# Graph network: attention layers, edge messages, then neighbour aggregation

A Trainium2 kernel in raw Bass, and a series of changes to it. Each change is traced through the code, then its result is given.

The kernel handles 3125 nodes as 25 tiles of 125 and walks each tile's incoming edges in chunks of 8 neighbour slots. In each of four attention layers the GpSimd engine gathers neighbour rows into two halves of `rows`, the vector engine makes scores with a running maximum, the scalar engine takes Exp, and the vector engine weights the rows into `prod`. The tensor engine sums `prod` into `acc_ps` and one-hot sender counts into `cnt_ps` with identity matmuls; the projection of a finished tile, `tile_rest`, runs during the next tile, or after the tile loop for a layer's last tile. An edge-message stage and neighbour aggregation follow. Counting semaphores order the engines, and drains or semaphore round trips order dependent vector instructions.

## The inputs

The reference program's inputs, by name, type and shape:

~~~text
x: float32 [3125, 64]
src: int32 [100000]
dst: int32 [100000]
edge_attr_64: float32 [100000, 64]
L0_gnn_Ws: float32 [4, 64, 256]
L0_gnn_attn_l: float32 [4, 4, 64]
L0_gnn_attn_r: float32 [4, 4, 64]
L0_gnn_gat_bias: float32 [4, 256]
L0_gnn_h_bias: float32 [64]
L1_gnn_msg_W1: float32 [192, 128]
L1_gnn_msg_b1: float32 [128]
L1_gnn_msg_W2: float32 [128, 64]
L1_gnn_msg_b2: float32 [64]
L1_gnn_node_W1: float32 [128, 128]
L1_gnn_node_b1: float32 [128]
L1_gnn_node_W2: float32 [128, 64]
L1_gnn_node_b2: float32 [64]
L1_gnn_ln_scale: float32 [64]
L1_gnn_ln_offset: float32 [64]
L2_gnn_Wl: float32 [3, 64, 64]
L2_gnn_Wr: float32 [3, 64, 64]
L2_gnn_b: float32 [3, 64]
L2_gnn_gamma: float32 [3, 64]
L2_gnn_beta: float32 [3, 64]
L2_gnn_Wp: float32 [64, 192]
L2_gnn_bp: float32 [64]
L3_gnn_W: float32 [64, 64]
L3_gnn_b: float32 [64]
~~~

## The kernel

This version passes the check below. Parts that the changes do not touch are left out, as marked.

~~~python
from contextlib import ExitStack
import numpy as np
import concourse.bass as bass
from concourse import mybir
from concourse.alu_op_type import AluOpType as ALU
f32 = mybir.dt.float32
bf16 = mybir.dt.bfloat16
f16 = mybir.dt.float16
i32 = mybir.dt.int32
ACT = mybir.ActivationFunctionType
AX = mybir.AxisListType
N, E, D = 3125, 100000, 64
P = 125
T = N // P
GT = 5
NG = T // GT
ROWLEN = P
NROW = E // ROWLEN
HALF = NROW // 2
BLK = 4
NBLK = E // BLK
CH = 8
BPC = CH // BLK
HEADS = 4
L0, L2 = 4, 3
HID = 128
KEYCAP = 4095
KEYMUL = 4096
FAR = -1.0e30
MAXG = E // CH + (E // P) // CH + 3 * T + 2
AW = HEADS * (D + 1)
ROW0 = D + 1 + HEADS + 1
WIN = 784
WT, WP = 7, 112
BANK = 512
EXACT = 2048
RING = 5
PASSES = L2 + 1
def build(nc, x_in, src_in, dst_in, attr_in, W0, al0, ar0, gb0, hb0, mW1, mb1, mW2, mb2, nW1, nb1,
          nW2, nb2, lnS, lnO, Wl2, Wr2, b2_, gam2, bet2, Wp2, bp2, W3, b3, out):
    ctx = ExitStack()
    with ctx:
        def sb(name, shape, dt=f32):
            return ctx.enter_context(nc.sbuf_tensor(name, shape, dt))
        def pb(name, shape):
            return ctx.enter_context(nc.psum_tensor(name, shape, f32))
        def sem(name):
            return ctx.enter_context(nc.semaphore(name))
        def dram(name, shape, dt=f32):
            return nc.dram_tensor(name, shape, dt, kind="Internal").ap()
# ... lines 51 to 53 left out
        rec_d = dram("rec_d", [MAXG, P, CH + BPC], i32)
        tab0_d = dram("tab0_d", [N + 1, ROW0])
        tab1_d = dram("tab1_d", [N + 1, HID + 1])
        tab2_d = dram("tab2_d", [N + 1, D])
        hist_d = dram("hist_d", [64 * 64, 1])
        cnt_d = dram("cnt_d", [L0 * WIN, N], f16)
        invd_d = dram("invd_d", [N])
        ident = sb("ident", [128, 128])
        ones = sb("ones", [1, 128])
        tail_end = sb("tail_end", [1, 1], i32)
# ... lines 64 to 70 left out
        padrow = sb("padrow", [1, HID + 1 + HEADS + 1])
        ident16 = sb("ident16", [128, 128], f16)
        zeros16 = sb("zeros16", [P, BANK], f16)
        dense_i = sb("dense_i", [1, 1], i32)
        arena = sb("arena", [128, 23620])
        at = {"first": 0, "sums": 0}
        def share(part, parts, shape, dt=f32):
            words = int(np.prod(shape)) if dt in (f32, i32) else (int(np.prod(shape)) + 1) // 2
            lo = at[part]
            at[part] = lo + words
            assert at[part] <= 23620, (part, at[part])
            v = arena[0:parts, lo:lo + words]
            v = v if dt == f32 else v.bitcast(dt)[:, 0:int(np.prod(shape))]
            names = ["a", "b", "c"][:len(shape)]
            if len(shape) > 1:
                v = v.rearrange(f"p ({' '.join(names)}) -> p {' '.join(names)}", **dict(zip(names, shape)))
            return v
# ... lines 88 to 164 left out
        OHC = NROW // T
# ... lines 166 to 202 left out
        WL = sb("WL", [D, L0 + 1, 2 * HEADS])
# ... lines 204 to 208 left out
        def bank(b, parts=128, n=1):
            return ps[0:parts, b * BANK:(b + n) * BANK]
# ... lines 211 to 269 left out
        s_rows = sem("rows_ready")
        s_free = sem("rows_free")
        s_z = sem("scores_ready")
        s_p = sem("probs_ready")
        s_u = sem("tile_sums_ready")
        s_uTp = sem("sums_transposed")
# ... lines 276 to 304 left out
        s_pre = sem("node_parts_staged")
        s_hidp = sem("hidden_made")
        s_hid = sem("hidden_rectified")
        s_msg = sem("messages_made")
        s_msgu = sem("messages_used")
        s_oh = sem("one_hots_made")
        s_hist = sem("counts_made")
        s_histo = sem("counts_summed")
        s_histst = sem("counts_stored")
        s_deg = sem("counts_gathered")
        s_srcc = sem("senders_loaded")
        s_out = sem("output_ready")
        s_own = sem("tile_begun")
        s_ones = sem("one_hots_of_chunk_made")
        s_prod = sem("weighted_rows_made")
        s_accp = sem("weighted_rows_summed")
        s_cnt = sem("window_counted")
        s_cntu = sem("one_hots_used")
        s_cb = sem("counts_copied")
        s_ctTp = sem("window_counts_transposed")
        s_ctT = sem("window_transpose_copied")
        s_cntst = sem("window_counts_stored")
        s_dense = sem("count_bound_made")
        s_invd = sem("inverse_degrees_made")
        s_invst = sem("inverse_degrees_stored")
        s_invb = sem("inverse_degrees_spread")
        s_parts = sem("feature_parts_made")
        s_ring = [sem(f"counts_landed{i}") for i in range(RING)]
        s_ringf = sem("counts_tile_used")
        s_aggp = sem("sums_in_psum")
        s_aggT = sem("sums_copied")
# ... lines 336 to 345 left out
        MAXC = MAXG - 1
        def wait_reg(eng, sem_, value):
            eng.wait_ge(sem_, value).then_inc(s_gate, 1)
        def is_dense(eng):
            return eng.value_load(dense_i[0:1, 0:1], min_val=0, max_val=1)
        def chunk_range(eng, t):
            lo = eng.value_load(cs_i[0:1, bass.ds(t, 1)], min_val=0, max_val=MAXC)
            hi = eng.value_load(cs_i[0:1, bass.ds(t + 1, 1)], min_val=1, max_val=MAXC)
            return lo, hi
        def chunk_count(eng):
            return eng.value_load(cs_i[0:1, T:T + 1], min_val=2, max_val=MAXC)
        block = ctx.enter_context(nc.Block())
        @block.sync
        def _(eng):
            with nc.allow_non_contiguous_dma("the receivers of every 125th edge, and node records"):
                eng.dma_start(firsts_i[:, :], dst_in.rearrange("(k m) -> m k", m=ROWLEN)[0:1, :])\
                   .then_inc(s_first, 16)
                for l in range(L0):
                    eng.dma_start(W0k[:, l, :, :], W0[l].rearrange("k (h d) -> k h d", h=HEADS)).then_inc(s_w0, 16)
                    for hh in range(2):
                        eng.dma_start(W0s[hh * D:(hh + 1) * D, l, :, :],
                                      W0[l].rearrange("k (a b d) -> k b a d", a=2, b=2)[:, hh]).then_inc(s_w0, 16)
                eng.dma_start(alr[:, 0, :, :, :], al0.unsqueeze(0).to_broadcast([D, L0, HEADS, D])).then_inc(s_w0, 16)
                eng.dma_start(alr[:, 1, :, :, :], ar0.unsqueeze(0).to_broadcast([D, L0, HEADS, D])).then_inc(s_w0, 16)
# ... lines 370 to 420 left out
                def load_index(c, b):
                    eng.dma_start(idx[:, b, :], rec_d[bass.ds(c, 1)].rearrange("o p c -> (o p) c"))\
                       .then_inc(s_idx[b], 16)
                def relay_pass(k, landed, per_chunk):
                    with eng.Fori(0, pairs) as n:
                        following = eng.snap((n + 1) % pairs)
                        for b in range(2):
                            eng.wait_ge(landed[b], (k * pairs + n + 1) * 16 * per_chunk).then_inc(s_rows, 1)
                            load_index(following * 2 + b, b)
# ... lines 430 to 450 left out
        def _(eng):
# ... lines 452 to 500 left out
            def scatter_table(table, width, k):
                for t in range(T):
                    eng.indirect_dma_start(out=table, out_offset=bass.IndirectOffsetOnAxis(ap=perm[:, t:t + 1], axis=0),
                                           in_=tab[:, t, 0:width], in_offset=None).then_inc(s_tabst, 16)
                wait_reg(eng, s_tabst, (k + 1) * 16 * T)
            attr_blocks = attr_in.rearrange("(k m) d -> k (m d)", m=BLK)
            def gather_pass(k, table, width, landed, edges=False):
                with eng.Fori(0, pairs) as n:
                    for b in range(2):
                        eng.wait_ge(s_idx[b], (k * pairs + n + 1) * 16)
                        wait_reg(eng, s_free, (k * pairs + n) * 2 + b + 1)
                        for s in range(CH):
                            eng.indirect_dma_start(out=rows[:, b, s, 0:width], out_offset=None, in_=table,
                                                   in_offset=bass.IndirectOffsetOnAxis(ap=idx[:, b, s:s + 1], axis=0))\
                               .then_inc(landed[b], 16)
# ... lines 516 to 521 left out
            with eng.Fori(0, L0) as layer:
                wait_reg(eng, s_tabr, (layer + 1) * T)
                scatter_table(tab0_d, ROW0, layer)
                gather_pass(layer, tab0_d, ROW0, s_land)
            eng.wait_ge(s_tab1, 2)
            scatter_table(tab1_d, HID + 1, L0)
# ... lines 528 to 532 left out
            dense = is_dense(eng)
            with eng.If(dense == 1):
                eng.wait_ge(s_cntst, 16 * (L0 * T + 1))
                eng.wait_ge(s_invd, 1)
                with eng.Fori(0, PASSES) as layer:
                    for t in range(T):
                        b = t % RING
                        wait_reg(eng, s_ringf, layer * T + (t + 1))
                        eng.indirect_dma_start(out=cring[:, b, :], out_offset=None, in_=cnt_d,
                                               in_offset=bass.IndirectOffsetOnAxis(ap=perm[:, t:t + 1], axis=0))\
                           .then_inc(s_ring[b], 16)
            with eng.If(dense == 0):
                with eng.Fori(0, PASSES) as layer:
                    wait_reg(eng, s_tab2, layer + 1)
# ... lines 547 to 552 left out
            eng.wait_ge(s_outst, 16 * T)
        @block.scalar
        def _(eng):
            def deviations(k):
                eng.wait_ge(s_var, k)
                eng.activation(std[:, :], stat[:, :], ACT.Sqrt).then_inc(s_std, 1)
            deviations(1)
            for g in range(NG):
                j = slice(g * GT, (g + 1) * GT)
                eng.wait_ge(s_itr, g + 1)
                eng.activation(tr5[0:D, :, :], tr_ps[0:D, :, 0:P], ACT.Copy).then_inc(s_itrs, 1)
                eng.wait_ge(s_imm, g + 1)
                eng.activation(tab[:, j, D + 1:D + 1 + HEADS], mm_ps[:, :, 0:HEADS], ACT.Copy)
                eng.activation(er[:, j, :], mm_ps[:, :, HEADS:2 * HEADS], ACT.Copy)
                eng.drain().then_inc(s_tabr, GT)
            def tile_rest(layer, t):
                done = layer * T + t + 1
                eng.wait_ge(s_hn, done)
                eng.activation(hs[:, :], hn_ps, ACT.Copy).then_inc(s_hs, 1)
                eng.activation(tab[:, bass.ds(t, 1), 0:D].rearrange("p o d -> p (o d)"), hn_ps, ACT.Copy)
                eng.wait_ge(s_hTp, done)
                eng.activation(hT[:, :], hT_ps, ACT.Copy).then_inc(s_hT, 1)
                eng.wait_ge(s_elr, done)
                eng.activation(tab[:, bass.ds(t, 1), D + 1:D + 1 + HEADS].rearrange("p o d -> p (o d)"),
                               elr_ps[:, 0:HEADS], ACT.Copy)
                eng.activation(er[:, bass.ds(t, 1), :].rearrange("p o d -> p (o d)"),
                               elr_ps[:, HEADS:2 * HEADS], ACT.Copy)
                eng.drain().then_inc(s_tabr, 1)
                eng.wait_ge(s_cntst, done * 16)
                eng.wait_ge(s_ctTp, done)
                eng.activation(ctT, ctT_ps[:, :, 0:P], ACT.Copy).then_inc(s_ctT, 1)
                eng.wait_ge(s_ctT, done)
                eng.dma_start(cnt_d[bass.ds(layer * WIN, WIN), bass.ds(t * P, P)].rearrange("(k p) i -> p k i", p=WP),
                              ctT).then_inc(s_cntst, 16)
            eng.wait_ge(s_cs, 1)
            chunks = chunk_count(eng)
            with eng.Fori(0, L0) as layer:
                with eng.Fori(0, T) as t:
                    lo, hi = chunk_range(eng, t)
                    done = layer * T + t + 1
                    eng.wait_ge(s_z, layer * chunks + lo + 1)
                    eng.activation(pe[:, :, :], pz[:, :, :], ACT.Exp).then_inc(s_p, 1)
                    with eng.If(t > 0):
                        tile_rest(layer, eng.snap((t + (T - 1)) % T))
                    with eng.Fori(lo + 1, hi) as c:
                        eng.wait_ge(s_z, layer * chunks + c + 1)
                        eng.activation(pe[:, :, :], pz[:, :, :], ACT.Exp).then_inc(s_p, 1)
                    eng.wait_ge(s_cnt, done)
                    eng.activation(cb.rearrange("p (b c) -> p b c", b=2), cnt_ps, ACT.Copy).then_inc(s_cb, 1)
                    eng.wait_ge(s_uTp, done)
                    eng.activation(uT[:, :, :], uT_ps, ACT.Copy).then_inc(s_uT, 1)
                tile_rest(layer, T - 1)
            eng.wait_ge(s_wTp, 1)
            eng.activation(wT[:, :, :], wT_ps, ACT.Copy).then_inc(s_wT, 1)
            deviations(2)
            for g in range(NG):
                j = slice(g * GT, (g + 1) * GT)
                eng.wait_ge(s_tr, g + 1)
                eng.activation(tr5[0:D, :, :], tr_ps[0:D, :, 0:P], ACT.Copy).then_inc(s_trs, 1)
                eng.wait_ge(s_mm, g + 1)
                eng.activation(tab[:, j, 0:HID], mm_ps, ACT.Copy).then_inc(s_mms, 1)
            eng.drain().then_inc(s_tab1, 1)
            with eng.Fori(0, T) as t:
                lo, hi = chunk_range(eng, t)
                with eng.Fori(lo, hi) as c:
                    eng.wait_ge(s_rows, chunks * L0 + c + 1)
                    eng.activation(at_s[:, :, :], attr[:, bass.ds(c % 2, 1), :, :].rearrange("p o s d -> p (o s) d"),
                                   ACT.Copy).then_inc(s_at, 1)
                    eng.wait_ge(s_atTp, c + 1)
                    eng.activation(atT[:, :, :], atT_ps, ACT.Copy).then_inc(s_atT, 1)
                    for q in range(2):
                        eng.wait_ge(s_hidp, c * 2 + q + 1)
                        eng.activation(hidT[:, q, :, :], hid_ps[q], ACT.Relu).then_inc(s_hid, 1)
            eng.wait_ge(s_w1, 16 * 13)
            for g in range(NG):
                eng.wait_ge(s_tr, NG + g + 1)
                eng.activation(tr5[:, :, :], tr_ps[:, :, 0:P], ACT.Copy).then_inc(s_trs, 1)
                eng.wait_ge(s_mm, NG + g + 1)
                eng.activation(zT5[:, :, :], mmT_ps[:, :, 0:P], ACT.Relu, bias=nb1c[:, 0:1]).then_inc(s_mms, 1)
            deviations(3)
            deviations(4)
            eng.wait_ge(s_trall, 1)
            eng.activation(hTall, tiles_ps[0:D, :, 0:P], ACT.Copy).then_inc(s_hTc, 1)
            dense = is_dense(eng)
            def gathered_sums(k):
                with eng.If(dense == 0):
                    eng.wait_ge(s_aggtr, k)
                    eng.activation(aggT[0:D, :].rearrange("p (t n) -> p t n", n=P), tiles_ps[0:D, :, 0:P], ACT.Copy)\
                       .then_inc(s_aggT, 1)
            with eng.Fori(0, L2) as layer:
# ... lines 643 to 648 left out
                eng.wait_ge(s_scale, layer + 1)
                eng.activation(hTall, yT, ACT.Relu, bias=bnst[:, 6:7], scale=bnst[:, 5:6]).then_inc(s_hTall, 1)
                eng.wait_ge(s_back, layer + 1)
                eng.activation(tab[:, :, 0:D], tiles_ps[0:P, :, 0:D], ACT.Copy).then_inc(s_backc, 1)
            deviations(5)
            eng.wait_ge(s_trall, 2)
            eng.activation(hTall, tiles_ps[0:D, :, 0:P], ACT.Copy).then_inc(s_hTc, 1)
            deviations(6)
            gathered_sums(PASSES)
        @block.tensor
        def _(eng):
# ... lines 660 to 667 left out
            for g in range(NG):
                if g:
                    eng.wait_ge(s_tabr, g * GT)
                for j in range(GT):
                    last = eng.transpose(tr_ps[0:D, j, 0:P], h[:, g * GT + j, :], ident[0:P, 0:P])
                last.then_inc(s_itr, 1)
                eng.wait_ge(s_itrs, g + 1)
                for j in range(GT):
                    last = eng.matmul(mm_ps[:, j, 0:2 * HEADS], tr5[0:D, j, :], WL[:, 0, :], start=True, stop=True)
                last.then_inc(s_imm, 1)
            eng.wait_ge(s_cs, 1)
            chunks = chunk_count(eng)
            eng.wait_ge(s_tabr, T)
            def sum_chunk(c):
                wait_reg(eng, s_prod, c + 1)
                for k in range(CH):
                    last = eng.matmul(acc_ps, ident[0:P, 0:P], prod[:, k, :, :], start=(k == 0), stop=(k == CH - 1))
                last.then_inc(s_accp, 1)
                wait_reg(eng, s_ones, c + 1)
                for k in range(CH):
                    for b in range(2):
                        last = eng.matmul(cnt_ps[:, b, :], ident16[0:P, 0:P],
                                          onehot[:, k, b * (WIN // 2):(b + 1) * (WIN // 2)],
                                          start=False, stop=False, skip_group_check=True)
                last.then_inc(s_cntu, 1)
            def tile_rest(layer, t):
                done = layer * T + t + 1
                wait_reg(eng, s_uT, done)
                wl = W0s[:, bass.ds(layer, 1), :, :].rearrange("p o k d -> p (o k) d")
                eng.matmul(hn_ps, uT[:, 0, :], wl[:, 0, :], start=True, stop=False)
                eng.matmul(hn_ps, uT[:, 1, :], wl[:, 1, :], start=False, stop=False)
                eng.matmul(hn_ps, ident[0:P, 0:P], gbs[:, bass.ds(layer, 1), :].rearrange("p o d -> p (o d)"),
                           start=False, stop=True).then_inc(s_hn, 1)
                wait_reg(eng, s_hs, done)
                eng.transpose(hT_ps, hs[:, :], ident[0:P, 0:P]).then_inc(s_hTp, 1)
                wait_reg(eng, s_hT, done)
                eng.matmul(elr_ps, hT[:, :], WL[:, bass.ds(layer + 1, 1), :].rearrange("p o d -> p (o d)"),
                           start=True, stop=True).then_inc(s_elr, 1)
                wait_reg(eng, s_cb, done + 1)
                for k in range(WT):
                    last = eng.transpose(ctT_ps[:, k, 0:P], cb[:, k * WP:(k + 1) * WP], ident16[0:P, 0:P])
                last.then_inc(s_ctTp, 1)
            with eng.Fori(0, L0) as layer:
                with eng.Fori(0, T) as t:
                    done = layer * T + t + 1
                    lo, hi = chunk_range(eng, t)
                    wait_reg(eng, s_own, done)
                    own = tab[:, bass.ds(t, 1), 0:D + 1].to_broadcast([P, HEADS, D + 1])
                    eng.matmul(acc_ps, ident[0:P, 0:P], own, start=True, stop=True).then_inc(s_accp, 1)
                    wait_reg(eng, s_cb, done)
                    for b in range(2):
                        eng.matmul(cnt_ps[:, b, :], ident16[0:P, 0:P], zeros16[:, 0:WIN // 2], start=True, stop=False,
                                   skip_group_check=True)
                    with eng.If(t > 0):
                        tile_rest(layer, eng.snap((t + (T - 1)) % T))
                    with eng.Fori(lo, hi) as c:
                        sum_chunk(layer * chunks + c)
                    for b in range(2):
                        last = eng.matmul(cnt_ps[:, b, :], ident16[0:P, 0:P], zeros16[:, 0:WIN // 2], start=False, stop=True,
                                          skip_group_check=True)
                    last.then_inc(s_cnt, 1)
                    wait_reg(eng, s_u, done)
                    for k in range(2):
                        last = eng.transpose(uT_ps[:, k, :], u[:, 2 * k:2 * k + 2, :].rearrange("p h d -> p (h d)"),
                                             ident[0:P, 0:P])
                    last.then_inc(s_uTp, 1)
                tile_rest(layer, T - 1)
            eng.wait_ge(s_w2, 16 * 9)
            eng.wait_ge(s_ctT, L0 * T)
            for k in range(10):
                last = eng.transpose(wT_ps[:, k, :], wnat[:, k, :], ident[0:D, 0:D])
            last.then_inc(s_wTp, 1)
            eng.wait_ge(s_w1, 16 * 13)
            eng.wait_ge(s_h, 2)
            for g in range(NG):
                if g == 0:
                    eng.wait_ge(s_wT, 1)
                for j in range(GT):
                    last = eng.transpose(tr_ps[0:D, j, 0:P], h[:, g * GT + j, :], ident[0:P, 0:P])
                last.then_inc(s_tr, 1)
                eng.wait_ge(s_trs, g + 1)
# ... lines 749 to 759 left out
            with eng.Fori(0, T) as t:
                lo, hi = chunk_range(eng, t)
                wait_reg(eng, s_oh, t + 1)
                for k in range(OHC):
                    last = eng.matmul(hist_ps, oh[:, 0, k, :], oh[:, 1, k, :], start=(k == 0), stop=(k == OHC - 1))
                last.then_inc(s_hist, 1)
                with eng.Fori(lo, hi) as c:
                    wait_reg(eng, s_at, c + 1)
                    for k in range(CH // 2):
                        last = eng.transpose(atT_ps[:, k, :], at_s[:, 2 * k:2 * k + 2, :].rearrange("p s d -> p (s d)"),
                                             ident[0:P, 0:P])
                    last.then_inc(s_atTp, 1)
                    wait_reg(eng, s_atT, c + 1)
                    for q in range(2):
                        eng.matmul(hid_ps[q], W1c[q * D:(q + 1) * D, :], atT[q * D:(q + 1) * D, :, :],
                                   start=True, stop=False)
                        wait_reg(eng, s_pre, c * 2 + q + 1)
                        for k in range(CH // 2):
                            last = eng.matmul(hid_ps[q][:, k, :], pre_s[:, 2 * k + q, :], ident[0:P, 0:P],
                                              start=False, stop=(k == CH // 2 - 1))
                        last.then_inc(s_hidp, 1)
                    for q in range(2):
# ... lines 782 to 786 left out
            for g in range(NG):
                for j in range(GT):
                    last = eng.transpose(tr_ps[:, j, 0:P], cat[:, g * GT + j, :], ident[0:P, 0:P])
                last.then_inc(s_tr, 1)
                eng.wait_ge(s_trs, NG + g + 1)
# ... lines 792 to 801 left out
            def transpose_features(k):
                eng.wait_ge(s_h, 2 + k)
                for t in range(T):
                    last = eng.transpose(tiles_ps[0:D, t, 0:P], h[:, t, :], ident[0:P, 0:P])
                last.then_inc(s_trall, 1)
                eng.wait_ge(s_hTc, k)
# ... lines 808 to 859 left out
        def _(eng):
            V = nc.vector
# ... lines 862 to 954 left out
            with eng.Fori(0, T) as t:
                lo, hi = chunk_range(eng, t)
                V.tensor_copy(cur[:, :], edge_cur[:, bass.ds(t, 1), :].rearrange("p o c -> p (o c)"))
                with eng.Fori(lo, hi) as c:
# ... lines 959 to 965 left out
                    V.drain()
                    V.scalar_tensor_tensor(vmask[:, 1, :], iota8[:, :], cur[:, 2:3], vmask[:, 0, :], ALU.is_lt, ALU.mult)
                    eng.wait_ge(s_recfree, c + 1)
                    wait_reg(eng, s_rawrdy, c + 1)
                    V.drain()
                    V.scalar_tensor_tensor(prod[:, 0, 0, 0:CH], raw, float(-N), vmask[:, 1, :], ALU.add, ALU.mult)
                    V.tensor_tensor(cur[:, :], cur[:, :], step3[:, :], ALU.add)
                    V.tensor_copy(rec[:, CH:CH + BPC], bix)
                    V.drain()
                    V.tensor_scalar(rec[:, 0:CH], prod[:, 0, 0, 0:CH], float(N), None, ALU.add)
                    V.drain().then_inc(s_recm, 1)
            eng.wait_ge(s_w0, 16 * (3 * L0 + 4))
            V.memset(WL[:, :, :], 0.0)
            V.drain()
            for k in range(2):
                for l in range(L0):
                    V.tensor_tensor(sq[0:D, 0:HEADS, :], W0k[:, l, :, :], alr[:, k, l, :, :], ALU.mult)
                    V.drain()
                    V.tensor_reduce(WL[:, l, k * HEADS:(k + 1) * HEADS], sq[0:D, 0:HEADS, :], AX.X, ALU.add)
# ... lines 985 to 987 left out
            def normed(k, inp, outp, relu):
                V.tensor_reduce(stat[:, :], inp[:, :, :], AX.X, ALU.add)
                V.drain()
                V.tensor_scalar(stat[:, :], stat[:, :], 1.0 / D, None, ALU.mult)
                V.drain()
                V.tensor_tensor(xc[:, :, :], inp[:, :, :], stat[:, :].unsqueeze(2).to_broadcast([P, T, D]), ALU.subtract)
                V.drain()
                V.tensor_tensor(sq[:, :, :], xc[:, :, :], xc[:, :, :], ALU.mult)
                V.drain()
                V.tensor_reduce(stat[:, :], sq[:, :, :], AX.X, ALU.add)
                V.drain()
                V.tensor_scalar(stat[:, :], stat[:, :], 1.0 / D, 1e-5, ALU.mult, ALU.add).then_inc(s_var, 1)
                eng.wait_ge(s_std, k)
                V.reciprocal(rstd[:, :], std[:, :])
                V.drain()
                V.tensor_tensor(sq[:, :, :], xc[:, :, :], rstd[:, :].unsqueeze(2).to_broadcast([P, T, D]), ALU.mult)
                V.drain()
                if relu:
# ... lines 1006 to 1012 left out
            V.memset(tab[:, :, D:D + 1], 1.0)
            V.memset(wofs[:, :], 0.0)
            V.drain().then_inc(s_h, 1)
            V.sem_inc(s_free, 2)
            V.sem_inc(s_cntu, 1)
            V.sem_inc(s_cb, 1)
            V.sem_inc(s_cntst, 16)
            with eng.Fori(0, L0) as layer:
                wait_reg(eng, s_tabr, (layer + 1) * T)
                with eng.Fori(0, T) as t:
                    lo, hi = chunk_range(eng, t)
                    own = tab[:, bass.ds(t, 1), :].rearrange("p o c -> p (o c)")
                    er_t = er[:, bass.ds(t, 1), :].rearrange("p o c -> p (o c)")
                    V.drain()
                    V.tensor_tensor(mnew[:, :], own[:, D + 1:D + 1 + HEADS], er_t, ALU.add)
                    V.memset(acc[:, :, :], 0.0)
                    V.memset(rsave[:, :], 0.0)
                    V.drain().then_inc(s_own, 1)
                    V.scalar_tensor_tensor(zz[:, CH, :], mnew[:, :], 0.2, mnew[:, :], ALU.mult, ALU.max)
                    V.drain()
                    with eng.Fori(lo, hi) as c:
                        eng.wait_ge(s_rows, layer * chunks + c + 1)
                        R = rows[:, bass.ds(c % 2, 1), :, :].rearrange("p o s c -> p (o s) c")
                        V.tensor_tensor(zz[:, 0:CH, :], R[:, :, D + 1:D + 1 + HEADS],
                                        er_t.unsqueeze(1).to_broadcast([P, CH, HEADS]), ALU.add)
                        V.drain()
                        V.scalar_tensor_tensor(zz[:, 0:CH, :], zz[:, 0:CH, :], 0.2, zz[:, 0:CH, :], ALU.mult, ALU.max)
                        V.drain()
                        V.tensor_reduce(mnew[:, :], zz[:, :, :].rearrange("p s h -> p h s"), AX.X, ALU.max)
                        V.drain()
                        V.tensor_tensor(pz[:, :, :], zz[:, :, :], mnew[:, :].unsqueeze(1).to_broadcast([P, CH + 1, HEADS]),
                                        ALU.subtract).then_inc(s_z, 1)
                        V.drain()
                        V.tensor_copy(zz[:, CH, :], mnew[:, :])
                        eng.wait_ge(s_p, layer * chunks + c + 1)
                        V.tensor_tensor(acc[:, :, :], acc[:, :, :],
                                        rsave[:, :].unsqueeze(2).to_broadcast([P, HEADS, D + 1]), ALU.mult)
                        V.drain()
                        eng.wait_ge(s_accp, c + (layer * chunks + layer * T + t + 1))
                        V.tensor_tensor(acc[:, :, :], acc[:, :, :], acc_ps, ALU.add)
                        V.tensor_copy(rsave[:, :], pe[:, CH, :])
                        V.tensor_tensor(prod, R[:, :, 0:D + 1].unsqueeze(2).to_broadcast([P, CH, HEADS, D + 1]),
                                        pe[:, 0:CH, :].unsqueeze(3).to_broadcast([P, CH, HEADS, D + 1]), ALU.mult)
                        V.tensor_scalar(ids8[:, :], R[:, :, ROW0 - 1], wofs[:, 0:1], None, ALU.add).then_inc(s_free, 1)
                        V.drain().then_inc(s_prod, 1)
                        eng.wait_ge(s_cntu, c + (layer * chunks + 1))
                        for k in range(CH):
                            last = V.tensor_scalar(onehot[:, k, :], iota_w, ids8[:, k:k + 1], None, ALU.is_equal)
                        last.then_inc(s_ones, 1)
                    V.drain()
                    V.tensor_tensor(acc[:, :, :], acc[:, :, :],
                                    rsave[:, :].unsqueeze(2).to_broadcast([P, HEADS, D + 1]), ALU.mult)
                    V.drain()
                    eng.wait_ge(s_accp, hi + (layer * chunks + layer * T + t + 1))
                    V.tensor_tensor(acc[:, :, :], acc[:, :, :], acc_ps, ALU.add)
                    V.drain()
                    V.reciprocal(rden[:, :], acc[:, :, D])
                    V.drain()
                    V.tensor_tensor(u[:, :, :], acc[:, :, 0:D], rden[:, :].unsqueeze(2).to_broadcast([P, HEADS, D]),
                                    ALU.mult).then_inc(s_u, 1)
                V.tensor_scalar(wofs[:, :], wofs[:, :], float(-WIN), None, ALU.add)
                V.drain()
            eng.wait_ge(s_tabr, (L0 + 1) * T)
            V.tensor_tensor(x[:, :, :], x[:, :, :], tab[:, :, 0:D], ALU.add)
# ... lines 1077 to 1096 left out
            with eng.Fori(0, T) as t:
                lo, hi = chunk_range(eng, t)
                hl = hilo[:, :, bass.ds(t * OHC, OHC)]
                for k in range(2):
# ... lines 1101 to 1105 left out
                with eng.Fori(lo, hi) as c:
                    wait_reg(eng, s_rows, chunks * L0 + c + 1)
                    R = rows[:, bass.ds(c % 2, 1), :, :].rearrange("p o s c -> p (o s) c")
                    for q in range(2):
# ... lines 1110 to 1112 left out
                    V.drain()
                    eng.wait_ge(s_at, c + 1).then_inc(s_free, 1)
                    for q in range(2):
                        eng.wait_ge(s_msg, c * 2 + q + 1)
# ... lines 1117 to 1119 left out
                        V.scalar_tensor_tensor(msgs[:, q, :, :], msgs[:, q, :, :], 0.0,
                                               real[:, q::2].unsqueeze(2).to_broadcast([P, CH // 2, D]), ALU.max, ALU.mult)
                    V.drain()
                    V.tensor_reduce(msum[:, :], msgs[:, :, :, :].rearrange("p q k d -> p d (q k)"), AX.X, ALU.add)
# ... lines 1124 to 1157 left out
            def sum_pass(k):
                with eng.Fori(0, T) as t:
                    lo, hi = chunk_range(eng, t)
                    V.memset(macc[:, :], 0.0)
                    with eng.Fori(lo, hi) as c:
                        eng.wait_ge(s_rows, chunks * k + c + 1)
                        R = rows[:, bass.ds(c % 2, 1), :, :].rearrange("p o s c -> p (o s) c")
                        V.tensor_reduce(msum[:, :], R[:, :, 0:D].rearrange("p s d -> p d s"), AX.X, ALU.add)\
                         .then_inc(s_free, 1)
                        V.drain()
                        V.tensor_tensor(macc[:, :], macc[:, :], msum[:, :], ALU.add)
# ... lines 1169 to 1173 left out
            def sums(k, scaled):
                with eng.If(dense == 1):
# ... lines 1176 to 1184 left out
                    if scaled:
                        V.tensor_tensor(aggT, allT_ps, invd_b, ALU.mult).then_inc(s_aggT, 1)
                    else:
                        V.tensor_copy(aggT, allT_ps).then_inc(s_aggT, 1)
# ... lines 1189 to 1196 left out
            with eng.Fori(0, L2) as layer:
# ... lines 1198 to 1214 left out
                V.drain()
                V.tensor_scalar(bnst[:, 1:2], bnst[:, 3:4], 1.0 / N, 1e-5, ALU.mult, ALU.add).then_inc(s_bn, 1)
                eng.wait_ge(s_bns, layer + 1)
                V.reciprocal(bnst[:, 7:8], bnst[:, 2:3])
# ... lines 1219 to 1253 left out
_INS = ['x', 'src', 'dst', 'edge_attr_64', 'L0_gnn_Ws', 'L0_gnn_attn_l', 'L0_gnn_attn_r', 'L0_gnn_gat_bias',
# ... lines 1255 to 1257 left out
def kernel(**inputs):
# ... lines 1259 to 1262 left out
    for name in _INS:
        a = np.ascontiguousarray(inputs[name])
        arrays[f"in_{name}_dram"] = a
        args.append(nc.dram_tensor(f"in_{name}_dram", a.shape, mybir.dt.from_np(a.dtype), kind="ExternalInput").ap())
    args.append(nc.dram_tensor("out_0_dram", [N, D], f32, kind="ExternalOutput").ap())
# ... lines 1268 to 1271 left out
~~~

## The check

Each version is built for the chip and then run in the instruction-level simulator with its race detector on. The run must end, and the outputs must be finite and agree with the reference within bounds. A version can fail by a data race (a PSUM bank conflict among them), a semaphore race, a deadlock, NaN or inf, wrong values, a read of memory that it has not written, or a refusal by the build. The simulator fills memory that was never written with NaN and refuses most reads of bytes that still belong to an earlier tile.

## Change 1, to the kernel above

~~~diff
--- before.py
+++ after.py
@@ -32,6 +32,7 @@
 ROW0 = D + 1 + HEADS + 1
 WIN = 784
 WT, WP = 7, 112
+ASL = 2
 BANK = 512
 EXACT = 2048
 RING = 5
@@ -317,6 +318,7 @@
         s_own = sem("tile_begun")
         s_ones = sem("one_hots_of_chunk_made")
         s_prod = sem("weighted_rows_made")
+        s_proda = sem("last_slots_weighted")
         s_accp = sem("weighted_rows_summed")
         s_cnt = sem("window_counted")
         s_cntu = sem("one_hots_used")
@@ -565,6 +567,17 @@
                 eng.activation(tab[:, j, D + 1:D + 1 + HEADS], mm_ps[:, :, 0:HEADS], ACT.Copy)
                 eng.activation(er[:, j, :], mm_ps[:, :, HEADS:2 * HEADS], ACT.Copy)
                 eng.drain().then_inc(s_tabr, GT)
+            def exp_chunk(layer, t, c):
+                eng.wait_ge(s_z, layer * chunks + c + 1)
+                eng.activation(pe[:, :, :], pz[:, :, :], ACT.Exp)
+                eng.drain().then_inc(s_p, 1)
+                eng.wait_ge(s_accp, c + (layer * chunks + layer * T + t + 1))
+                for s in range(CH - ASL, CH):
+                    for hh in range(HEADS):
+                        last = eng.activation(prod[:, s, hh, :],
+                                              rows[:, bass.ds(c % 2, 1), s, 0:D + 1].rearrange("p o c -> p (o c)"),
+                                              ACT.Copy, scale=pe[:, s, hh:hh + 1])
+                last.then_inc(s_proda, 1)
             def tile_rest(layer, t):
                 done = layer * T + t + 1
                 eng.wait_ge(s_hn, done)
@@ -590,13 +603,11 @@
                 with eng.Fori(0, T) as t:
                     lo, hi = chunk_range(eng, t)
                     done = layer * T + t + 1
-                    eng.wait_ge(s_z, layer * chunks + lo + 1)
-                    eng.activation(pe[:, :, :], pz[:, :, :], ACT.Exp).then_inc(s_p, 1)
+                    exp_chunk(layer, t, lo)
                     with eng.If(t > 0):
                         tile_rest(layer, eng.snap((t + (T - 1)) % T))
                     with eng.Fori(lo + 1, hi) as c:
-                        eng.wait_ge(s_z, layer * chunks + c + 1)
-                        eng.activation(pe[:, :, :], pz[:, :, :], ACT.Exp).then_inc(s_p, 1)
+                        exp_chunk(layer, t, c)
                     eng.wait_ge(s_cnt, done)
                     eng.activation(cb.rearrange("p (b c) -> p b c", b=2), cnt_ps, ACT.Copy).then_inc(s_cb, 1)
                     eng.wait_ge(s_uTp, done)
@@ -681,6 +692,8 @@
             def sum_chunk(c):
                 wait_reg(eng, s_prod, c + 1)
                 for k in range(CH):
+                    if k == CH - ASL:
+                        wait_reg(eng, s_proda, c + 1)
                     last = eng.matmul(acc_ps, ident[0:P, 0:P], prod[:, k, :, :], start=(k == 0), stop=(k == CH - 1))
                 last.then_inc(s_accp, 1)
                 wait_reg(eng, s_ones, c + 1)
@@ -1036,28 +1049,31 @@
                         V.tensor_tensor(zz[:, 0:CH, :], R[:, :, D + 1:D + 1 + HEADS],
                                         er_t.unsqueeze(1).to_broadcast([P, CH, HEADS]), ALU.add)
                         V.drain()
+                        V.tensor_tensor(acc[:, :, :], acc[:, :, :],
+                                        rsave[:, :].unsqueeze(2).to_broadcast([P, HEADS, D + 1]), ALU.mult)
+                        V.tensor_scalar(ids8[:, :], R[:, :, ROW0 - 1], wofs[:, 0:1], None, ALU.add)
                         V.scalar_tensor_tensor(zz[:, 0:CH, :], zz[:, 0:CH, :], 0.2, zz[:, 0:CH, :], ALU.mult, ALU.max)
                         V.drain()
                         V.tensor_reduce(mnew[:, :], zz[:, :, :].rearrange("p s h -> p h s"), AX.X, ALU.max)
                         V.drain()
                         V.tensor_tensor(pz[:, :, :], zz[:, :, :], mnew[:, :].unsqueeze(1).to_broadcast([P, CH + 1, HEADS]),
                                         ALU.subtract).then_inc(s_z, 1)
-                        V.drain()
-                        V.tensor_copy(zz[:, CH, :], mnew[:, :])
-                        eng.wait_ge(s_p, layer * chunks + c + 1)
-                        V.tensor_tensor(acc[:, :, :], acc[:, :, :],
-                                        rsave[:, :].unsqueeze(2).to_broadcast([P, HEADS, D + 1]), ALU.mult)
-                        V.drain()
                         eng.wait_ge(s_accp, c + (layer * chunks + layer * T + t + 1))
                         V.tensor_tensor(acc[:, :, :], acc[:, :, :], acc_ps, ALU.add)
+                        eng.wait_ge(s_p, layer * chunks + c + 1)
                         V.tensor_copy(rsave[:, :], pe[:, CH, :])
-                        V.tensor_tensor(prod, R[:, :, 0:D + 1].unsqueeze(2).to_broadcast([P, CH, HEADS, D + 1]),
-                                        pe[:, 0:CH, :].unsqueeze(3).to_broadcast([P, CH, HEADS, D + 1]), ALU.mult)
-                        V.tensor_scalar(ids8[:, :], R[:, :, ROW0 - 1], wofs[:, 0:1], None, ALU.add).then_inc(s_free, 1)
-                        V.drain().then_inc(s_prod, 1)
+                        V.tensor_copy(zz[:, CH, :], mnew[:, :])
+                        V.tensor_tensor(prod[:, 0:CH - ASL],
+                                        R[:, 0:CH - ASL, 0:D + 1].unsqueeze(2).to_broadcast([P, CH - ASL, HEADS, D + 1]),
+                                        pe[:, 0:CH - ASL, :].unsqueeze(3).to_broadcast([P, CH - ASL, HEADS, D + 1]), ALU.mult)\
+                         .then_inc(s_prod, 1)
                         eng.wait_ge(s_cntu, c + (layer * chunks + 1))
                         for k in range(CH):
+                            if k == 2:
+                                eng.wait_ge(s_proda, layer * chunks + c + 1)
                             last = V.tensor_scalar(onehot[:, k, :], iota_w, ids8[:, k:k + 1], None, ALU.is_equal)
+                            if k == 2:
+                                last.then_inc(s_free, 1)
                         last.then_inc(s_ones, 1)
                     V.drain()
                     V.tensor_tensor(acc[:, :, :], acc[:, :, :],
~~~

The change moves the weighting of the last `ASL` slots of `prod` to the scalar engine and reorders the vector engine's chunk loop around it. Two things are to be checked: whether the scalar writes to `prod` fall between the previous chunk's matmuls and the `sum_chunk` reads, and whether `s_free` is raised only after both engines have read `rows`.

`exp_chunk` waits for `s_accp` >= `c + (layer * chunks + layer * T + t + 1)`. That semaphore rises once per tile for the own rows and once per chunk, so every chunk before c is summed; the Trainium skill has MATMULs complete in program order, so `prod` slots 6 and 7 have been read. The vector engine writes only slots 0 to 5. `eng.drain()` completes `pe` before the eight scaled copies, `s_proda` rises on the eighth of a strict FIFO queue, and `sum_chunk` awaits it at k = 6.

The vector engine reads `R` for `zz`, `ids8` and `prod`, all ahead of the comparisons in its FIFO queue. It awaits `s_proda` before k == 2, and that comparison carries the chunk's one `s_free` increment. With 2 initial counts, the gather of chunk i needs i + 1, so chunk i - 2 is freed.

The copy into `zz[:, CH, :]` follows the `s_p` wait, which follows `s_z` from the subtraction, and two drains separate the `ids8` write from its readers. A drain lies between the previous chunk's writes to `acc` and `rsave` and the scaling, and two lie between the scaling and the addition. The next Exp awaits an `s_z` that the vector engine raises after it has read `pe` and awaited `s_proda`. The `s_accp` count that the scalar engine awaits does not depend on chunk c's sum, and `s_proda` rises before the scalar engine's `tile_rest`, so the new waits close no circle.

Verdict: it passes the check.

Result: the version passed the check.

## Change 2, on top of change 1

~~~diff
--- before.py
+++ after.py
@@ -1060,9 +1060,10 @@
                                         ALU.subtract).then_inc(s_z, 1)
                         eng.wait_ge(s_accp, c + (layer * chunks + layer * T + t + 1))
                         V.tensor_tensor(acc[:, :, :], acc[:, :, :], acc_ps, ALU.add)
+                        V.tensor_scalar(ids8[:, :], R[:, :, ROW0 - 1], wofs[:, 0:1], None, ALU.add)
+                        V.tensor_copy(zz[:, CH, :], mnew[:, :])
                         eng.wait_ge(s_p, layer * chunks + c + 1)
                         V.tensor_copy(rsave[:, :], pe[:, CH, :])
-                        V.tensor_copy(zz[:, CH, :], mnew[:, :])
                         V.tensor_tensor(prod[:, 0:CH - ASL],
                                         R[:, 0:CH - ASL, 0:D + 1].unsqueeze(2).to_broadcast([P, CH - ASL, HEADS, D + 1]),
                                         pe[:, 0:CH - ASL, :].unsqueeze(3).to_broadcast([P, CH - ASL, HEADS, D + 1]), ALU.mult)\
~~~

The change adds a second computation of `ids8` after the `acc_ps` addition and moves the copy into `zz[:, CH, :]` ahead of the `s_p` wait. Two things are to be checked: whether the subtraction into `pz` has read `zz[:, CH, :]` before the copy overwrites it, and whether the later `ids8` write has completed before the `onehot` comparisons read it.

The subtraction into `pz` reads all of `zz`, including `zz[:, CH, :]`, and carries `s_z`. The scalar engine awaits `s_z` before Exp and raises `s_p` after it, so the `s_p` wait is what proves the subtraction finished. The copy into `zz[:, CH, :]` now precedes that wait. Ahead of it stand the `s_accp` wait, the `acc` addition and the `ids8` write. The awaited `s_accp` count is reached by the previous chunk's sum, or by the own-row matmul, and neither depends on this subtraction. No drain intervenes, so the overwrite of `zz` is unordered against the read: a data race.

The second `ids8` write has the same gap. `s_p` reaches back only to the subtraction, which is ahead of that write, and no drain lies between that write and the comparisons. This fault is met later, because the copy into `zz` comes first.

On a chip two vector instructions separate the read from the copy, and the Trainium skill states that one intervening instruction removed its measured same-engine read-after-write hazard; `ids8` is rewritten with equal values. The detector's rule is what breaks.

Verdict: it fails with a data race.

Result: the version failed with a data race.

~~~text
RaceCondition: Single-core race (core 0)
WRITE(zz) without proper synchronization with prior op READ(zz) which is DVE instruction #1019, but this WRITE is only synchronized with DVE instructions through #1018.
Prior Instruction I-3582 : DVE TensorTensor out=[dt.float32@pz_set:[[36, 125], [1, 36]]] in=[dt.float32@zz_set:[[36, 125], [1, 36]], dt.float32@mnew_set:[[4, 125], [0, 9], [1, 4]]] op=AluOpType.subtract  update:S[scores_ready]++1
Current Instruction I-3596 : DVE TensorCopy out=[dt.float32@zz_set+32:[[36, 125], [1, 4]]] in=[dt.float32@mnew_set:[[4, 125], [1, 4]]] 
~~~

## Change 3, on top of change 1

~~~diff
--- before.py
+++ after.py
@@ -1060,6 +1060,7 @@
                                         ALU.subtract).then_inc(s_z, 1)
                         eng.wait_ge(s_accp, c + (layer * chunks + layer * T + t + 1))
                         V.tensor_tensor(acc[:, :, :], acc[:, :, :], acc_ps, ALU.add)
+                        V.tensor_scalar(ids8[:, :], R[:, :, ROW0 - 1], wofs[:, 0:1], None, ALU.add)
                         eng.wait_ge(s_p, layer * chunks + c + 1)
                         V.tensor_copy(rsave[:, :], pe[:, CH, :])
                         V.tensor_copy(zz[:, CH, :], mnew[:, :])
~~~

The change repeats the `ids8` computation after the addition of `acc_ps` to `acc`, keeping the earlier one. Two things are to be checked: whether the repeated write to `ids8` has completed before the `onehot` comparisons take it as their scalar operand, and whether the half of `rows` behind `R` is still held, with `s_free` not yet raised, when the repeat reads it.

The repeated `V.tensor_scalar(ids8[:, :], ...)` stands after the `acc` addition and ahead of the `s_p` wait. Its readers are the comparisons, each taking `ids8[:, k:k + 1]`. In between are the `s_p` wait, the copies into `rsave` and `zz[:, CH, :]`, the `prod` multiply and the `s_cntu` wait. `s_p` follows `s_z`, carried by the subtraction, which precedes the repeat; the awaited `s_cntu` count belongs to the previous chunk's one-hots, or is the initial one. No drain stands there, and both drains that covered the earlier `ids8` write come before the repeat. The comparison at k = 0 therefore reads `ids8` unordered against its last write.

For `rows`, `s_free` rises on the comparison at k == 2, behind the repeat in the strict FIFO queue. The gather of chunk i needs i + 1 counts, 2 initial plus one per chunk, so the half behind `R` is still held.

The repeat stores equal values, and three vector instructions lie between it and the first comparison, so a chip would not be harmed. The race detector's rule is broken all the same: a data race on `ids8`.

Verdict: it fails with a data race.

Result: the version failed with a data race.

~~~text
RaceCondition: Single-core race (core 0)
READ(ids8) without proper synchronization with prior op WRITE(ids8) which is DVE instruction #1021, but this READ is only synchronized with DVE instructions through #1019.
Prior Instruction I-3595 : DVE TensorScalarPtr out=[dt.float32@ids8_set:[[8, 125], [1, 8]]] in=[dt.float32@rows_set:R[DVE_tmp_3576][[2064, 125], [129, 8]], dt.float32@wofs_set:[[1, 125], [1, 1]]] op0=AluOpType.add reverse0=False op1=AluOpType.bypass reverse1=False apply_transpose=False is_tensor_scalar_addr=False is_scalar_tensor_tensor=False is_tensor_tensor_scan=False negate_second_output=False 
[cut]
~~~
